# Deeper first-pass rings for normalisation input and convolution bands in idle FFN slots, with band sends split into parts and a rebalanced first normalisation

A Trainium2 kernel in raw Bass, reviewed for correctness before it was run.

## The reference

~~~python
import numpy as np
import jax
import jax.numpy as jnp
def _softmax(x, axis=-1):
    return jax.nn.softmax(x, axis=axis)
def _gelu(x):
    return jax.nn.gelu(x, approximate=True)
def _silu(x):
    return jax.nn.silu(x)
def _sigmoid(x):
    return jax.nn.sigmoid(x)
def _layernorm(x, axis=-1, eps=1e-5):
    m = jnp.mean(x, axis=axis, keepdims=True)
    v = jnp.var(x, axis=axis, keepdims=True)
    return (x - m) / jnp.sqrt(v + eps)
def _scatter_add(tgt, idx, src, axis=0):
    return tgt.at[idx].add(src)
def _segment_sum(src, seg, n):
    return jax.ops.segment_sum(src, seg, n)
kernel_name = 'mk_metaformer_d1_conv_nhwc96_1182cf'
def setup_inputs(seed: int = 0):
    np.random.seed(seed)
    _w = jnp.asarray
    def _rec_inputs():
        import jax
        import jax.numpy as jnp
        _gk = jax.random.key(seed)
        x = 0.0001108 + 1 * jax.random.normal(jax.random.fold_in(_gk, 1), (32, 112, 112, 96), jnp.float32)
        return x
    x = _rec_inputs()
    def _L0_conv_setup():
        import jax, jax.numpy as jnp
        import numpy as np
        CH = 96
        key = jax.random.key(seed)
        x = jax.random.normal(key, (32, 112, 112, CH), dtype=jnp.float32)
        base = jnp.array([[1.0, 0.0, -1.0], [0.0, 1.0, 0.0], [-1.0, 0.0, 1.0]], dtype=jnp.float32)
        kernel = jnp.tile(base[:, :, None, None], (1, 1, 1, CH))
        return {'x': x, 'kernel': kernel}
    _L0_conv_all = _L0_conv_setup()
    _L0_conv_in = {k: v for k, v in _L0_conv_all.items() if k in ('kernel', )}
    del _L0_conv_all
    def _L0_ffn_setup():
        import jax, jax.numpy as jnp
        import numpy as np
        def _float_quantize(x, exp_bits, man_bits):
            bias = 2 ** (exp_bits - 1) - 1
            _, e = jnp.frexp(x)
            e = e - 1
            e = jnp.maximum(e, 1 - bias)
            scale = jnp.exp2((e - man_bits).astype(x.dtype))
            q = jnp.round(x / scale) * scale
            max_val = jnp.asarray((2.0 - 2.0 ** (-man_bits)) * 2.0 ** bias, x.dtype)
            q = jnp.where(jnp.abs(q) > max_val, jnp.sign(q) * jnp.inf, q)
            return jnp.where(x == 0, jnp.zeros_like(x), q)
        EXP_MUL, MAN_MUL = (5, 2)
        EXP_ACC, MAN_ACC = (5, 10)
        q_mul = lambda x: _float_quantize(x, EXP_MUL, MAN_MUL)
        q_acc = lambda x: _float_quantize(x, EXP_ACC, MAN_ACC)
        def _qlinear(x, W, b):
            y = q_acc(jnp.einsum('bsk,nk->bsn', q_mul(x), q_mul(W)))
            return q_acc(y + q_mul(b))
        key = jax.random.key(seed)
        ks = jax.random.split(key, 5)
        n_embd, hidden = (96, 4 * 96)
        B, S = (16, 4096)
        s_in = 1.0 / np.sqrt(n_embd)
        s_h = 1.0 / np.sqrt(hidden)
        return {'x': jax.random.normal(ks[0], (B, S, n_embd), jnp.float32), 'W1': jax.random.normal(ks[1], (hidden, n_embd), jnp.float32) * s_in, 'b1': jax.random.normal(ks[2], (hidden,), jnp.float32) * s_in, 'W2': jax.random.normal(ks[3], (n_embd, hidden), jnp.float32) * s_h, 'b2': jax.random.normal(ks[4], (n_embd,), jnp.float32) * s_h}
    _L0_ffn_all = _L0_ffn_setup()
    _L0_ffn_in = {k: v for k, v in _L0_ffn_all.items() if k in ('W1', 'b1', 'W2', 'b2', )}
    del _L0_ffn_all
    return {
        "x": x,
        "L0_conv_kernel": _L0_conv_in["kernel"],
        "L0_ffn_W1": _L0_ffn_in["W1"],
        "L0_ffn_b1": _L0_ffn_in["b1"],
        "L0_ffn_W2": _L0_ffn_in["W2"],
        "L0_ffn_b2": _L0_ffn_in["b2"],
    }
def reference(x, L0_conv_kernel, L0_ffn_W1, L0_ffn_b1, L0_ffn_W2, L0_ffn_b2):
    import jax
    import jax.numpy as jnp
    def _L0_conv_ref(x, kernel):
        import jax, jax.numpy as jnp
        import numpy as np
        CH = 96
        y = jax.lax.conv_general_dilated(x, kernel, window_strides=(1, 1), padding='SAME', dimension_numbers=('NHWC', 'HWIO', 'NHWC'), feature_group_count=CH)
        return y + x
    def _L0_ffn_ref(x, W1, b1, W2, b2):
        import jax, jax.numpy as jnp
        import numpy as np
        def _float_quantize(x, exp_bits, man_bits):
            bias = 2 ** (exp_bits - 1) - 1
            _, e = jnp.frexp(x)
            e = e - 1
            e = jnp.maximum(e, 1 - bias)
            scale = jnp.exp2((e - man_bits).astype(x.dtype))
            q = jnp.round(x / scale) * scale
            max_val = jnp.asarray((2.0 - 2.0 ** (-man_bits)) * 2.0 ** bias, x.dtype)
            q = jnp.where(jnp.abs(q) > max_val, jnp.sign(q) * jnp.inf, q)
            return jnp.where(x == 0, jnp.zeros_like(x), q)
        EXP_MUL, MAN_MUL = (5, 2)
        EXP_ACC, MAN_ACC = (5, 10)
        q_mul = lambda x: _float_quantize(x, EXP_MUL, MAN_MUL)
        q_acc = lambda x: _float_quantize(x, EXP_ACC, MAN_ACC)
        def _qlinear(x, W, b):
            y = q_acc(jnp.einsum('bsk,nk->bsn', q_mul(x), q_mul(W)))
            return q_acc(y + q_mul(b))
        h = jax.nn.relu(_qlinear(x, W1, b1))
        y = _qlinear(h, W2, b2)
        return y
    def _gn(v, G=32, eps=1e-5):
        B_, H_, W_, C_ = v.shape
        g = v.reshape(B_, H_, W_, G, C_ // G)
        m = jnp.mean(g, axis=(1, 2, 4), keepdims=True)
        s = jnp.var(g, axis=(1, 2, 4), keepdims=True)
        return ((g - m) / jnp.sqrt(s + eps)).reshape(v.shape)
    def _ln_c(v, eps=1e-6):
        m = jnp.mean(v, axis=-1, keepdims=True)
        s = jnp.var(v, axis=-1, keepdims=True)
        return (v - m) / jnp.sqrt(s + eps)
    def _ln_t(v, eps=1e-5):
        m = jnp.mean(v, axis=-1, keepdims=True)
        s = jnp.var(v, axis=-1, keepdims=True)
        return (v - m) / jnp.sqrt(s + eps)
    def _to_tokens(v):
        B_, H_, W_, C_ = v.shape
        return v.reshape(B_, H_ * W_, C_)
    def _from_tokens(t, like):
        return t.reshape(like.shape)
    x = x + _L0_conv_ref(_ln_c(x), L0_conv_kernel)
    t = _to_tokens(x)
    t = t + _L0_ffn_ref(_ln_t(t), L0_ffn_W1, L0_ffn_b1, L0_ffn_W2, L0_ffn_b2)
    x = _from_tokens(t, x)
    return x
_drawn_inputs = setup_inputs
def setup_inputs(seed=0):
    import zlib
    import numpy as np
    out = dict(_drawn_inputs(seed))
    spreads = {}
    factors = {'L0_ffn_b2': 4.08}
    for name, (base, spread) in spreads.items():
        noise = np.random.default_rng([zlib.crc32(name.encode()), seed]).standard_normal(out[name].shape)
        drawn = base * np.exp(spread * noise) if base else spread * noise
        out[name] = jnp.asarray(drawn.astype(out[name].dtype))
    for name, factor in factors.items():
        out[name] = (out[name] * factor).astype(out[name].dtype)
    return out
~~~

## The kernel before

This version passed the check below.

~~~python
from contextlib import ExitStack
import concourse.bass as bass
from concourse import mybir
F32 = mybir.dt.float32
F16 = mybir.dt.float16
BF16 = mybir.dt.bfloat16
F8 = mybir.dt.float8e5
I16 = mybir.dt.int16
U16 = mybir.dt.uint16
ALU = mybir.AluOpType
ACT = mybir.ActivationFunctionType
DY = 3
DX = 3
PAIR = 2
CG = 1
TAPS = PAIR * DX
IMGS = 2
CW = 8
HALF = CW // 2
BAND_RING = 3
NORM_RING = 2
FFN_RING = 7
ACT_COLS = 6
EPS_C = 1e-6
EPS_T = 1e-5
ROUND8 = 2.0 ** 31
def metaformer(nc, x, conv_kernel, w1, b1, w2, b2, bands, out):
    B, H, W, C = x.shape
    HID = w1.shape[0]
    P = 128
    J = HID // P
    CHUNKS = W // CW
    UNIT = IMGS * CHUNKS
    GROUPS = C // PAIR
    NB = C * DX
    TOK = CW * H
    assert W % CW == 0 and C % PAIR == 0 and HID % P == 0 and HALF * H <= 512 and PAIR * IMGS * W <= 512
    assert B % IMGS == 0 and 2 * GROUPS % BAND_RING == 0
    assert 2 * UNIT % NORM_RING == 0 and 2 * UNIT % FFN_RING == 0
    with ExitStack() as ctx:
        def sb(name, shape, dt):
            return ctx.enter_context(nc.sbuf_tensor(name, shape, dt))
        def ps(name, shape, dt=F32):
            return ctx.enter_context(nc.psum_tensor(name, shape, dt))
        def sem(name):
            return ctx.enter_context(nc.semaphore(name))
        images = sb("images", [H, 2, IMGS, C, W], F32)
        xf = sb("xf", [P, FFN_RING, CW, C], F32)
        xn = sb("xn", [H, NORM_RING, CW, C], F32)
        band_ring = sb("band_ring", [H, BAND_RING, TAPS, H], F32)
        hid = sb("hid", [P, 2, J * TOK + P - H], F16)
        xt = sb("xt", [P, 2, TOK // 2], U16)
        xq = sb("xq", [H, 2, HALF, P], BF16)
        y = sb("y", [H, 2, CW, C], F16)
        w1t = sb("w1t", [C, HID], F16)
        w2t = sb("w2t", [P, J, C], F16)
        b1q = sb("b1q", [P, J], F32)
        b2q = sb("b2q", [H, C], F16)
        ident = sb("ident", [P, P], BF16)
        stats = sb("stats", [H, 2, 2, CW, 3], F32)
        std = sb("std", [H, 2, 2, CW], F32)
        rstd = sb("rstd", [H, 2, CW], F32)
        neg_mean = sb("neg_mean", [H, 2, CW], F32)
        eps = sb("eps", [H, 2], F32)
        conv_ps = ps("conv_ps", [P, 2, 512])
        hid_ps = ps("hid_ps", [P, 2, 2, 512])
        xt_ps = ps("xt_ps", [P, 1024], BF16)
        y_ps = ps("y_ps", [P, 512])
        rstd_t = xt_ps[0:H, 512:512 + 2 * CW].bitcast(F32)
        xq_8 = xq[:, :, :, :].bitcast(F8).rearrange("p b v (c o) -> p b v c o", o=2)
        xt_8 = xt[:, :, :].bitcast(F8).rearrange("p b (v h o) -> p b v o h", v=HALF, o=2)
        STAGED_FROM = UNIT
        QUARTERS = 4
        QGROUPS = GROUPS // QUARTERS
        QB = NB // QUARTERS
        band_stage = images[:, 1, :, :, :].rearrange("p i c w -> p (i c w)")[:, 0:2 * QB * H] \
            .rearrange("p (s g n h) -> p s g n h", s=2, g=QGROUPS, h=H)
        xf_flat = xf[:, :, :, :].rearrange("p r w c -> p (r w c)")
        free = [0]
        def staged(parts, n):
            a = xf_flat[0:parts, free[0]:free[0] + n]
            free[0] += n
            assert free[0] <= FFN_RING * CW * C
            return a
        ones = staged(H, 2 * H)
        PARTS = 3
        part_rows = [slice(32 * k, 32 * k + DY) for k in range(PARTS)]
        KP = 32 * (PARTS - 1) + DY
        shift = staged(KP, H).bitcast(BF16)
        is_centre = staged(KP, 1)
        taps_in = staged(KP, NB)
        taps = staged(KP, NB)
        part = staged(KP, NB).bitcast(BF16)[:, 0:NB]
        taps_16 = staged(KP, NB).bitcast(BF16)[:, 0:NB]
        w1f = staged(P, J * C).rearrange("p (j c) -> p j c", j=J)
        w2f = staged(C, HID)
        w_16 = staged(P, HID).bitcast(BF16)[:, 0:HID]
        w_8 = staged(P, HID).bitcast(F8)[:, 0:HID]
        b1_in = staged(P, J)
        b1_8 = staged(P, J).bitcast(F8)[:, 0:J]
        b2_in = staged(H, C)
        b2_8 = staged(H, C).bitcast(F8)[:, 0:C]
        SETUP_COLS = 4
        SETUPS = H // SETUP_COLS
        STEP_SETUPS = 5
        band_ps = [bank[0:H, 0:SETUP_COLS * QB] for bank in
                   (conv_ps[:, 0], conv_ps[:, 1], y_ps, *(hid_ps[:, k, u] for k in range(2) for u in range(2)))]
        BANKS = len(band_ps)
        w1_in, w2_in, small_in, taps_sem = sem("w1_in"), sem("w2_in"), sem("small_in"), sem("taps_in")
        consts = sem("consts")
        prep = sem("prep")
        w_mm, w_copied = sem("w_mm"), sem("w_copied")
        band_mm = sem("band_mm")
        band_col = [sem("band_col_dve"), sem("band_col_act")]
        bands_out = [sem(f"bands_out{i}") for i in range(QUARTERS)]
        xn_in = [sem(f"xn_in{i}") for i in range(NORM_RING)]
        xf_in = [sem(f"xf_in{i}") for i in range(FFN_RING)]
        x_out = [sem(f"x_out{i}") for i in range(FFN_RING)]
        band_in = [sem(f"band_in{i}") for i in range(BAND_RING)]
        conv_mm, conv_saved, with_conv = sem("conv_mm"), sem("conv_saved"), sem("with_conv")
        stats_t_done, std_t_done, rstd_t_done = sem("stats_t_done"), sem("std_t_done"), sem("rstd_t_done")
        stats_c_done, std_c_done, rstd_c_done = sem("stats_c_done"), sem("std_c_done"), sem("rstd_c_done")
        neg_done = sem("neg_done")
        normed = [sem("normed_act"), sem("normed_dve")]
        xq_done, xt_mm, xt_copied = sem("xq_done"), sem("xt_mm"), sem("xt_copied")
        hid_mm, hid_cast, hid_biased, hid_quant = sem("hid_mm"), sem("hid_cast"), sem("hid_biased"), sem("hid_quant")
        y_mm, y_cast, y_biased, summed = sem("y_mm"), sem("y_cast"), sem("y_biased"), sem("summed")
        LOOP = 2 * UNIT
        CONV_AT = -UNIT - 1
        NORM_AT = -LOOP - 2
        LOOP_AT = 5
        TOTAL = B * CHUNKS
        LAST = max(0, (TOTAL - LOOP - 4 - LOOP_AT) // LOOP)
        END = TOTAL + 3
        def ffn_in(t):
            return 0 <= t < TOTAL
        def norm_in(t):
            return 0 <= t + LOOP < TOTAL
        def conv_channels(t):
            m, k = divmod(t - CONV_AT, UNIT)
            return range(C * k // UNIT, C * (k + 1) // UNIT) if 0 <= m < B // IMGS else range(0)
        def saved_in(t, lo, hi):
            return [ch // PAIR for ch in conv_channels(t)[lo:hi] if ch % PAIR == PAIR - 1]
        def wait(eng, s, n):
            if not (isinstance(n, int) and n <= 0):
                eng.wait_ge(s, n)
        def chunk_at(e):
            k = e % CHUNKS
            return (e // UNIT) % 2, e // CHUNKS % IMGS, slice(CW * k, CW * k + CW)
        def dma_count(r, e, ring, per=LOOP):
            return (per // ring) * 16 * r + 16 * (e // ring + 1)
        def setups(c, t):
            n = STEP_SETUPS * (t - NORM_AT)
            return range(n, min(n + STEP_SETUPS, QUARTERS * SETUPS)) if c == t and n >= 0 else range(0)
        def run(eng, step):
            for c in range(NORM_AT - 1, LOOP_AT):
                step(0, c, c)
            if LAST:
                with eng.Fori(0, LAST) as r:
                    for c in range(LOOP_AT, LOOP_AT + LOOP):
                        step(r, c, c)
            for c in range(LOOP_AT, END - LOOP * LAST):
                step(LAST, c, LOOP * LAST + c)
        with nc.Block() as block:
            @block.gpsimd
            def _(pool):
                for i, v in enumerate((EPS_T, EPS_C)):
                    op = pool.memset(eps[:, i:i + 1], v)
                op.then_inc(consts, 1)
                pool.memset(ones, 1.0).then_inc(consts, 1)
                pool.memset(ident[:, :], 1.0).then_inc(consts, 1)
                pool.memset(shift, 0.0).then_inc(consts, 1)
                pool.memset(taps_16, 0.0).then_inc(consts, 1)
                pool.wait_ge(consts, 5)
                for k, rows in enumerate(part_rows):
                    if k:
                        pool.wait_ge(consts, 5 + 2 * k)
                    pool.affine_select(out=shift[rows, :], in_=ones[rows, :], pattern=[[1, 2 * H]],
                                       compare_op=ALU.is_equal, fill=0.0, base=-(H - 2),
                                       channel_multiplier=-1).then_inc(consts, 1)
                    pool.affine_select(out=is_centre[rows, :], in_=ones[rows, 0:1], pattern=[[1, 1]],
                                       compare_op=ALU.is_equal, fill=0.0, base=1,
                                       channel_multiplier=-1).then_inc(consts, 1)
                pool.wait_ge(consts, 11)
                pool.affine_select(out=ident[:, :], in_=ident[:, :], pattern=[[1, P]], compare_op=ALU.is_equal,
                                   fill=0.0, base=0, channel_multiplier=-1).then_inc(consts, 1)
                pool.memset(xq[:, :, :, C:P], 0.0).then_inc(consts, 1)
                pool.memset(hid[:, :, J * TOK:], 0.0).then_inc(consts, 1)
                def add_conv(r, e):
                    b, i, cols = chunk_at(e)
                    if e % UNIT == 0:
                        wait(pool, conv_saved, GROUPS * (2 * r + e // UNIT + 1))
                    pool.wait_ge(xf_in[e % FFN_RING], dma_count(r, e, FFN_RING))
                    x2 = xf[0:H, e % FFN_RING]
                    pool.tensor_tensor(x2, x2, images[:, b, i, :, cols].rearrange("p c w -> p w c"), ALU.add).then_inc(with_conv, 1)
                def add_ffn(r, e):
                    wait(pool, y_biased, LOOP * r + e + 1)
                    res = xf[0:H, e % FFN_RING]
                    pool.tensor_tensor(res, res, y[:, e % 2], ALU.add).then_inc(summed, CW)
                def step(r, c, t):
                    if ffn_in(t - 3):
                        add_ffn(r, c - 3)
                    if ffn_in(t + 2):
                        add_conv(r, c + 2)
                run(pool, step)
            @block.sync
            def _(sp):
                for rows in part_rows:
                    sp.dma_start(taps_in[rows, :].rearrange("p (d c) -> p d c", d=DX),
                                 conv_kernel.rearrange("y x i c -> y x (i c)")).then_inc(taps_sem, 16)
                sp.dma_start(w1f, w1.rearrange("(j p) c -> p j c", p=P)).then_inc(w1_in, 16)
                with nc.allow_non_contiguous_dma(reason="384 biases, once"):
                    sp.dma_start(b1_in[:, :], b1.rearrange("(j p) -> p j", p=P)).then_inc(small_in, 16)
                sp.dma_start(b2_in, b2.rearrange("(a c) -> a c", a=1).broadcast_to([H, C])).then_inc(small_in, 16)
                sp.dma_start(w2f, w2).then_inc(w2_in, 16)
                def chunk_of(dram, r, e):
                    n, cols = e // CHUNKS, chunk_at(e)[2]
                    if isinstance(r, int):
                        return dram[2 * IMGS * r + n, :, cols, :]
                    return dram[bass.ds(2 * IMGS * r + n, 1), :, cols, :].rearrange("b h w c -> (b h) w c")
                def load_xf(r, e):
                    sp.dma_start(xf[0:H, e % FFN_RING], chunk_of(x, r, e)).then_inc(xf_in[e % FFN_RING], 16)
                def store(r, e):
                    wait(sp, summed, CW * (LOOP * r + e + 1))
                    sp.dma_start(chunk_of(out, r, e), xf[0:H, e % FFN_RING]).then_inc(x_out[e % FFN_RING], 16)
                def load_xn(r, n):
                    for s in normed:
                        wait(sp, s, LOOP * r + n - NORM_RING + 1)
                    sp.dma_start(xn[:, n % NORM_RING], chunk_of(x, r, n)).then_inc(xn_in[n % NORM_RING], 16)
                def load_bands(r, c, t):
                    for ch in conv_channels(t):
                        if ch % PAIR == 0:
                            n = GROUPS * ((c - CONV_AT) // UNIT) + ch // PAIR
                            wait(sp, conv_mm, 2 * GROUPS * r + n - BAND_RING + 1)
                            sp.dma_start(band_ring[:, n % BAND_RING], bands[ch // PAIR]) \
                                .then_inc(band_in[n % BAND_RING], 16)
                def step(r, c, t):
                    if norm_in(t + 3):
                        load_xn(r, c + 3 + LOOP)
                    if ffn_in(t + 3):
                        wait(sp, x_out[(c + 3) % FFN_RING], dma_count(r, c + 3 - FFN_RING, FFN_RING))
                    if ffn_in(t - 3):
                        store(r, c - 3)
                    if ffn_in(t + 3):
                        load_xf(r, c + 3)
                    if t + 2 == CONV_AT:
                        for s in bands_out:
                            sp.wait_ge(s, 16)
                    load_bands(r, c + 2, t + 2)
                run(sp, step)
                for i in range(FFN_RING):
                    sp.wait_ge(x_out[i], dma_count(0, TOTAL - 1 - (TOTAL - 1 - i) % FFN_RING, FFN_RING))
            @block.tensor
            def _(pe):
                pe.wait_ge(consts, 14)
                pe.wait_ge(prep, 2)
                for j in range(J):
                    mm = pe.matmul(hid_ps[0:C, 0, 0, P * j:P * j + P], w_16[:, C * j:C * j + C], ident[:, :],
                                   start=True, stop=True)
                mm.then_inc(w_mm, 1)
                pe.wait_ge(prep, 4)
                for j in range(J):
                    mm = pe.matmul(hid_ps[:, 1, 0, C * j:C * j + C], w_16[0:C, P * j:P * j + P], ident[0:C, 0:C],
                                   start=True, stop=True)
                mm.then_inc(w_mm, 1)
                pe.wait_ge(prep, 31)
                pe.wait_ge(w_copied, 2)
                def build(n):
                    q, i = divmod(n, SETUPS)
                    if n >= BANKS:
                        pe.wait_ge(band_col[(n - BANKS) % 2], (n - BANKS) // 2 + 1)
                    for a in range(SETUP_COLS):
                        h = SETUP_COLS * i + a
                        mm = pe.matmul(band_ps[n % BANKS][:, QB * a:QB * (a + 1)], shift[:, H - 1 - h:2 * H - 1 - h],
                                       taps_16[:, QB * q:QB * (q + 1)], start=True, stop=True)
                    mm.then_inc(band_mm, 1)
                def to_channels(r, e):
                    wait(pe, xq_done, LOOP * r + e + 1)
                    wait(pe, xt_copied, LOOP * r + e)
                    for v in range(HALF):
                        mm = pe.matmul(xt_ps[:, H * v:H * v + H], xq[:, e % 2, v, :], ident[0:H, 0:H],
                                       start=True, stop=True, is_transpose=True)
                    mm.then_inc(xt_mm, 1)
                def ffn1_may_start(r, e):
                    wait(pe, xt_copied, LOOP * r + e + 1)
                    wait(pe, hid_cast, J * (LOOP * r + e))
                def ffn1_may_end(r, e):
                    wait(pe, hid_cast, J * (LOOP * r + e) + J - 2)
                def ffn1(r, e, j):
                    k = (J * e + j) % 2
                    for u in range(2):
                        mm = pe.matmul(hid_ps[:, k, u, 0:HALF * H], w1t[:, P * j:P * j + P],
                                       xt_8[0:C, e % 2, HALF // 2 * u:HALF // 2 * (u + 1)], start=True, stop=True)
                    mm.then_inc(hid_mm, 1)
                def ffn2(r, e, u, at_last=None):
                    n = 2 * (LOOP * r + e) + u
                    if u == 0:
                        wait(pe, hid_quant, LOOP * r + e + 1)
                    wait(pe, y_cast, n)
                    for w in range(HALF):
                        tok = (HALF * u + w) * H
                        for j in range(J):
                            if w == HALF - 1 and j == J - 1 and at_last:
                                at_last()
                            mm = pe.matmul(y_ps[:, C * w:C * w + C], hid[:, e % 2, TOK * j + tok:TOK * j + tok + P],
                                           w2t[:, j, :], start=(j == 0), stop=(j == J - 1))
                    mm.then_inc(y_mm, 1)
                def conv(r, c, t, ch, at_last=None):
                    m = (c - CONV_AT) // UNIT
                    g, i = divmod(ch, PAIR)
                    n = GROUPS * m + g
                    if i == 0:
                        if g == 0:
                            if t == CONV_AT:
                                for s in band_col:
                                    pe.wait_ge(s, QUARTERS * SETUPS // 2)
                            for s in normed:
                                wait(pe, s, LOOP * r + UNIT * (m + 1))
                        wait(pe, conv_saved, 2 * GROUPS * r + n - 1)
                        pe.wait_ge(band_in[n % BAND_RING], dma_count(r, n, BAND_RING, 2 * GROUPS))
                    dst = conv_ps[0:H, n % 2, IMGS * W * i:IMGS * W * (i + 1)].rearrange("p (m w) -> p m w", m=IMGS)
                    for dx in (1, 0, 2):
                        if dx == 2 and at_last:
                            at_last()
                        lo, hi = max(0, 1 - dx), min(W, W + 1 - dx)
                        mm = pe.matmul(dst[:, :, lo:hi], band_ring[:, n % BAND_RING, PAIR * dx + i, :],
                                       images[:, m % 2, :, ch, lo + dx - 1:hi + dx - 1], start=(dx == 1),
                                       stop=(dx == 2), skip_group_check=True)
                    if i == PAIR - 1:
                        mm.then_inc(conv_mm, 1)
                def convs(r, c, t, lo, hi, at_last=None):
                    chans = conv_channels(t)[lo:hi]
                    for ch in chans:
                        conv(r, c, t, ch, at_last if ch == chans[-1] else None)
                    if at_last and not len(chans):
                        at_last()
                def step(r, c, t):
                    for n in setups(c, t):
                        build(n)
                    if ffn_in(t - 1):
                        to_channels(r, c - 1)
                    convs(r, c, t, 1, 3, (lambda: ffn1_may_start(r, c - 1)) if ffn_in(t - 1) else None)
                    if ffn_in(t - 1):
                        ffn1(r, c - 1, 0)
                    convs(r, c, t, 3, C)
                    if ffn_in(t - 2):
                        ffn2(r, c - 2, 0, (lambda: ffn1_may_end(r, c - 1)) if ffn_in(t - 1) else None)
                    elif ffn_in(t - 1):
                        ffn1_may_end(r, c - 1)
                    if ffn_in(t - 1):
                        ffn1(r, c - 1, 1)
                        ffn1(r, c - 1, 2)
                    convs(r, c + 1, t + 1, 0, 1)
                    if ffn_in(t - 2):
                        ffn2(r, c - 2, 1)
                run(pe, step)
            @block.scalar
            def _(act):
                act.wait_ge(w_mm, 1)
                nc.scalar.activation(w1t[:, :], hid_ps[0:C, 0, 0, 0:HID], ACT.Identity).then_inc(w_copied, 1)
                act.wait_ge(w_mm, 2)
                nc.scalar.activation(w2t[:, :, :], hid_ps[:, 1, 0, 0:J * C].rearrange("p (j c) -> p j c", j=J),
                                     ACT.Identity).then_inc(w_copied, 1)
                def build(n):
                    q, i = divmod(n, SETUPS)
                    act.wait_ge(band_mm, n + 1)
                    if q >= 2 and i == 1:
                        act.wait_ge(bands_out[q - 2], 16)
                    nc.scalar.activation(band_stage[:, q % 2, :, :, SETUP_COLS * i:SETUP_COLS * (i + 1)],
                                         band_ps[n % BANKS].rearrange("p (h g n) -> p g n h", h=SETUP_COLS, n=TAPS),
                                         ACT.Identity).then_inc(band_col[1], 1)
                def send(q):
                    for s in band_col:
                        act.wait_ge(s, SETUPS // 2 * (q + 1))
                    act.dma_start(bands[QGROUPS * q:QGROUPS * (q + 1)].rearrange("g h n k -> h g n k"),
                                  band_stage[:, q % 2]).then_inc(bands_out[q], 16)
                def copy_xt(r, e):
                    wait(act, xt_mm, LOOP * r + e + 1)
                    nc.scalar.activation(xt[:, e % 2], xt_ps[:, 0:TOK // 2].bitcast(U16),
                                         ACT.Identity).then_inc(xt_copied, 1)
                def cast_hid(r, e, j):
                    k = (J * e + j) % 2
                    wait(act, hid_mm, J * (LOOP * r + e) + j + 1)
                    if j == 0:
                        wait(act, y_mm, 2 * (LOOP * r + e) - 2)
                    nc.scalar.activation(hid[:, e % 2, TOK * j:TOK * (j + 1)].rearrange("p (u n) -> p u n", u=2),
                                         hid_ps[:, k, :, 0:HALF * H], ACT.Identity).then_inc(hid_cast, 1)
                def cast_y(r, e, u):
                    n = 2 * (LOOP * r + e) + u
                    wait(act, y_mm, n + 1)
                    if u == 0:
                        wait(act, summed, CW * (LOOP * r + e - 1))
                    nc.scalar.activation(y[:, e % 2, HALF * u:HALF * u + HALF, :],
                                         y_ps[0:H, 0:HALF * C].rearrange("p (w c) -> p w c", c=C),
                                         ACT.Identity).then_inc(y_cast, 1)
                def normalise(r, n, lo, hi):
                    b, i, cols = chunk_at(n)
                    if lo == 0:
                        wait(act, neg_done, LOOP * r + n + 1)
                        wait(act, with_conv, LOOP * r + n - LOOP + 1)
                        if n == STAGED_FROM:
                            for s in bands_out:
                                act.wait_ge(s, 16)
                    for w in range(lo, hi):
                        op = nc.scalar.activation(images[:, b, i, :, cols.start + w], xn[:, n % NORM_RING, w, :],
                                                  ACT.Identity, bias=neg_mean[:, n % 2, w:w + 1],
                                                  scale=rstd[:, n % 2, w:w + 1])
                    if hi == ACT_COLS:
                        op.then_inc(normed[0], 1)
                def save_conv(r, c, t, lo, hi):
                    m = (c - CONV_AT) // UNIT
                    for g in saved_in(t, lo, hi):
                        n = GROUPS * m + g
                        wait(act, conv_mm, 2 * GROUPS * r + n + 1)
                        nc.scalar.activation(
                            images[:, m % 2, :, PAIR * g:PAIR * (g + 1), :].rearrange("p i c w -> p c i w"),
                            conv_ps[0:H, n % 2, 0:PAIR * IMGS * W].rearrange("p (c i w) -> p c i w", c=PAIR,
                                                                             i=IMGS),
                            ACT.Identity).then_inc(conv_saved, 1)
                def root_t(r, e):
                    wait(act, stats_t_done, LOOP * r + e + 1)
                    nc.scalar.activation(std[:, e % 2, 0, :], stats[:, e % 2, 0, :, 2], ACT.Sqrt,
                                         bias=eps[:, 0:1], scale=1.0 / C).then_inc(std_t_done, 1)
                def root_c(r, n):
                    wait(act, stats_c_done, LOOP * r + n + 1)
                    nc.scalar.activation(std[:, n % 2, 1, :], stats[:, n % 2, 1, :, 2], ACT.Sqrt,
                                         bias=eps[:, 1:2], scale=1.0 / C).then_inc(std_c_done, 1)
                def step(r, c, t):
                    for n in setups(c, t):
                        if n % 2:
                            build(n)
                        if n % SETUPS == SETUPS - 1:
                            send(n // SETUPS)
                    if ffn_in(t - 3):
                        cast_y(r, c - 3, 1)
                    if ffn_in(t - 1):
                        copy_xt(r, c - 1)
                    if norm_in(t + 1):
                        normalise(r, c + 1 + LOOP, 0, ACT_COLS // 2)
                    save_conv(r, c, t, 0, 1)
                    if norm_in(t + 1):
                        normalise(r, c + 1 + LOOP, ACT_COLS // 2, ACT_COLS)
                    if ffn_in(t - 1):
                        cast_hid(r, c - 1, 0)
                    save_conv(r, c, t, 1, 2)
                    save_conv(r, c, t, 3, C)
                    if ffn_in(t + 1):
                        root_t(r, c + 1)
                    save_conv(r, c, t, 2, 3)
                    if ffn_in(t - 2):
                        cast_y(r, c - 2, 0)
                    if norm_in(t + 2):
                        root_c(r, c + 2 + LOOP)
                    if ffn_in(t - 1):
                        cast_hid(r, c - 1, 1)
                        cast_hid(r, c - 1, 2)
                run(act, step)
            @block.vector
            def _(dve):
                dve.wait_ge(w1_in, 16)
                dve.tensor_copy(w_8[:, 0:J * C], w1f.rearrange("p j c -> p (j c)"),
                                saturate=False).then_inc(prep, 1)
                dve.wait_ge(prep, 1)
                dve.tensor_copy(w_16[:, 0:J * C], w_8[:, 0:J * C]).then_inc(prep, 1)
                dve.wait_ge(w_mm, 1)
                dve.wait_ge(w2_in, 16)
                dve.tensor_copy(w_8[0:C, :], w2f, saturate=False).then_inc(prep, 1)
                dve.wait_ge(prep, 3)
                dve.tensor_copy(w_16[0:C, :], w_8[0:C, :]).then_inc(prep, 1)
                dve.wait_ge(taps_sem, 16 * PARTS)
                dve.wait_ge(consts, 14)
                for rows in part_rows:
                    tv = taps[rows, :].rearrange("p (g d i) -> p d g i", d=DX, i=PAIR)
                    ti = taps_in[rows, :].rearrange("p (d g i) -> p d g i", d=DX, i=PAIR)
                    lo = GROUPS // 2
                    for d in range(DX):
                        for half in range(2):
                            gs = slice(lo * half, lo * (half + 1))
                            if d == 1:
                                op = dve.tensor_scalar(tv[:, d, gs], ti[:, d, gs], is_centre[rows, :], None, ALU.add)
                            else:
                                op = dve.tensor_copy(tv[:, d, gs], ti[:, d, gs])
                            op.then_inc(prep, 1)
                steps = 4 + 2 * DX * PARTS
                for k in range(PARTS):
                    dve.wait_ge(prep, steps)
                    for rows in part_rows[k:]:
                        dst = taps_16 if rows is part_rows[k] else part
                        dve.tensor_copy(dst[rows, :], taps[rows, :]).then_inc(prep, 1)
                        steps += 1
                    dve.wait_ge(prep, steps)
                    for rows in part_rows[k + 1:]:
                        dve.tensor_tensor(taps[rows, :], taps[rows, :], part[rows, :], ALU.subtract).then_inc(prep, 1)
                        steps += 1
                dve.wait_ge(small_in, 32)
                dve.tensor_copy(b1_8[:, :], b1_in[:, :], saturate=False).then_inc(prep, 1)
                dve.tensor_copy(b2_8, b2_in, saturate=False).then_inc(prep, 1)
                dve.wait_ge(prep, 33)
                dve.tensor_copy(b1q[:, :], b1_8[:, :]).then_inc(prep, 1)
                dve.tensor_copy(b2q[:, :], b2_8).then_inc(prep, 1)
                def build(n):
                    q, i = divmod(n, SETUPS)
                    dve.wait_ge(band_mm, n + 1)
                    if q >= 2 and i == 0:
                        dve.wait_ge(bands_out[q - 2], 16)
                    dve.tensor_copy(band_stage[:, q % 2, :, :, SETUP_COLS * i:SETUP_COLS * (i + 1)],
                                    band_ps[n % BANKS].rearrange("p (h g n) -> p g n h", h=SETUP_COLS, n=TAPS)) \
                        .then_inc(band_col[0], 1)
                def add_bias(r, e, j):
                    wait(dve, hid_cast, J * (LOOP * r + e) + j + 1)
                    part_j = hid[:, e % 2, TOK * j:TOK * (j + 1)]
                    dve.tensor_scalar(part_j, part_j, b1q[:, j:j + 1], None, ALU.add).then_inc(hid_biased, 1)
                def quantise(r, e):
                    wait(dve, hid_biased, J * (LOOP * r + e) + J)
                    bits = hid[:, e % 2, 0:J * TOK]
                    dve.tensor_scalar(bits.bitcast(U16), bits.bitcast(I16), ROUND8, -ROUND8, ALU.add,
                                      ALU.add).then_inc(hid_quant, 1)
                def moments(i, e, src):
                    for w in range(0, CW, 2):
                        op = dve.bn_stats(stats[:, e % 2, i, w:w + 2, :].rearrange("p w s -> p (w s)"),
                                          src[:, w:w + 2, :].rearrange("p w c -> p c w"))
                    return op
                def statistics_t(r, e):
                    wait(dve, with_conv, LOOP * r + e + 1)
                    wait(dve, xq_done, LOOP * r + e - 1)
                    moments(0, e, xf[0:H, e % FFN_RING]).then_inc(stats_t_done, 1)
                def statistics_c(r, n):
                    for s in normed:
                        wait(dve, s, LOOP * r + n - 1)
                    dve.wait_ge(xn_in[n % NORM_RING], dma_count(r, n, NORM_RING))
                    moments(1, n, xn[:, n % NORM_RING]).then_inc(stats_c_done, 1)
                def add_y_bias(r, e):
                    wait(dve, y_cast, 2 * (LOOP * r + e) + 2)
                    dve.tensor_tensor(y[:, e % 2], y[:, e % 2], b2q[:, :].unsqueeze(1).broadcast_to([H, CW, C]),
                                      ALU.add).then_inc(y_biased, 1)
                def invert_t(r, e):
                    wait(dve, xt_copied, LOOP * r + e)
                    wait(dve, std_t_done, LOOP * r + e + 1)
                    dve.reciprocal(rstd_t, std[:, e % 2, 0]).then_inc(rstd_t_done, 1)
                def invert_c(r, n):
                    wait(dve, std_c_done, LOOP * r + n + 1)
                    dve.reciprocal(rstd[:, n % 2], std[:, n % 2, 1]).then_inc(rstd_c_done, 1)
                def negate_mean(r, n):
                    wait(dve, rstd_c_done, LOOP * r + n + 1)
                    dve.scalar_tensor_tensor(out=neg_mean[:, n % 2, :], in0=stats[:, n % 2, 1, :, 1], scalar=-1.0,
                                             in1=rstd[:, n % 2], op0=ALU.mult, op1=ALU.mult).then_inc(neg_done, 1)
                def scale(r, e):
                    for w in range(CW):
                        op = dve.scalar_tensor_tensor(
                            out=xq_8[:, e % 2, w // 2, 0:C, w % 2], in0=xf[0:H, e % FFN_RING, w, :],
                            scalar=stats[:, e % 2, 0, w, 1:2], in1=rstd_t[:, w:w + 1].broadcast_to([H, C]),
                            op0=ALU.subtract, op1=ALU.mult, saturate=False)
                    op.then_inc(xq_done, 1)
                def normalise(r, n):
                    b, i, cols = chunk_at(n)
                    wait(dve, with_conv, LOOP * r + n - LOOP + 1)
                    if n == STAGED_FROM:
                        for s in bands_out:
                            dve.wait_ge(s, 16)
                    for w in range(ACT_COLS, CW):
                        op = dve.tensor_scalar(images[:, b, i, :, cols.start + w], xn[:, n % NORM_RING, w, :],
                                               stats[:, n % 2, 1, w, 1:2], rstd[:, n % 2, w:w + 1],
                                               ALU.subtract, ALU.mult)
                    op.then_inc(normed[1], 1)
                def step(r, c, t):
                    if norm_in(t + 1):
                        invert_c(r, c + 1 + LOOP)
                    if ffn_in(t - 2):
                        add_bias(r, c - 2, 0)
                    if norm_in(t + 1):
                        negate_mean(r, c + 1 + LOOP)
                        normalise(r, c + 1 + LOOP)
                    if ffn_in(t - 2):
                        add_bias(r, c - 2, 1)
                        add_bias(r, c - 2, 2)
                    if ffn_in(t - 3):
                        add_y_bias(r, c - 3)
                    if ffn_in(t - 2):
                        quantise(r, c - 2)
                    if ffn_in(t):
                        invert_t(r, c)
                    if ffn_in(t + 1):
                        statistics_t(r, c + 1)
                    if ffn_in(t):
                        wait(dve, rstd_t_done, LOOP * r + c + 1)
                    if norm_in(t + 2):
                        statistics_c(r, c + 2 + LOOP)
                    for n in setups(c, t):
                        if n % 2 == 0:
                            build(n)
                    if ffn_in(t):
                        scale(r, c)
                run(dve, step)
_INS = ["x", "L0_conv_kernel", "L0_ffn_W1", "L0_ffn_b1", "L0_ffn_W2", "L0_ffn_b2"]
def kernel(**inputs):
    import numpy as np
    import concourse.bacc as bacc
    from concourse.bass_utils import run_bass_kernel_spmd
    nc = bacc.Bacc("TRN2", target_bir_lowering=False, num_devices=1,
                   dynamic_dma_scratch_size=1024)
    arrays, args = {}, []
    for name in _INS:
        a = np.ascontiguousarray(inputs[name])
        arrays[f"in_{name}"] = a
        args.append(nc.dram_tensor(f"in_{name}", a.shape, mybir.dt.from_np(a.dtype), kind="ExternalInput").ap())
    H, C = inputs["x"].shape[1], inputs["x"].shape[3]
    bands = nc.dram_tensor("bands", (C // CG // 2, H, TAPS * CG, H), F32, kind="Internal").ap()
    out = nc.dram_tensor("out", inputs["x"].shape, F32, kind="ExternalOutput").ap()
    metaformer(nc, *args, bands, out)
    r = run_bass_kernel_spmd(nc, [arrays], core_ids=[0])
    return r.results[0]["out"]
~~~

## The change

The change shortens the prologue, before the FFN pipeline needs its seven `xf` slots. The first 28 normalisation chunks use a four-deep input ring (two `xn` slots plus `xf` slots 5 and 6), and the first convolution uses a six-deep band ring (three `band_ring` slots plus `xf` slots 1 to 3). Each quarter of the bands is sent to DRAM in four DMAs spread over steps, and consumers wait per quarter instead of for all of them. The two staging halves now sit in separate images, so overwriting each one waits only for its own quarters, and ScalarE takes five columns instead of six during the first unit.

~~~diff
--- before.py
+++ after.py
@@ -19,9 +19,12 @@
 HALF = CW // 2
 BAND_RING = 3
 NORM_RING = 2
 FFN_RING = 7
+FIRST_NORM_RING = 4
+FIRST_BAND_RING = 6
 ACT_COLS = 6
+FIRST_ACT_COLS = 5
 EPS_C = 1e-6
 EPS_T = 1e-5
 ROUND8 = 2.0 ** 31
 def metaformer(nc, x, conv_kernel, w1, b1, w2, b2, bands, out):
@@ -36,8 +39,10 @@
     TOK = CW * H
     assert W % CW == 0 and C % PAIR == 0 and HID % P == 0 and HALF * H <= 512 and PAIR * IMGS * W <= 512
     assert B % IMGS == 0 and 2 * GROUPS % BAND_RING == 0
     assert 2 * UNIT % NORM_RING == 0 and 2 * UNIT % FFN_RING == 0
+    assert FIRST_NORM_RING % NORM_RING == 0 and GROUPS % FIRST_BAND_RING == 0
+    assert TAPS * H <= CW * C and 1 + FIRST_BAND_RING - BAND_RING <= FFN_RING - FIRST_NORM_RING + NORM_RING
     with ExitStack() as ctx:
         def sb(name, shape, dt):
             return ctx.enter_context(nc.sbuf_tensor(name, shape, dt))
         def ps(name, shape, dt=F32):
@@ -68,31 +73,32 @@
         y_ps = ps("y_ps", [P, 512])
         rstd_t = xt_ps[0:H, 512:512 + 2 * CW].bitcast(F32)
         xq_8 = xq[:, :, :, :].bitcast(F8).rearrange("p b v (c o) -> p b v c o", o=2)
         xt_8 = xt[:, :, :].bitcast(F8).rearrange("p b (v h o) -> p b v o h", v=HALF, o=2)
-        STAGED_FROM = UNIT
         QUARTERS = 4
+        STAGED_AT = {UNIT: (0, 2), UNIT + CHUNKS: (1, 3)}
         QGROUPS = GROUPS // QUARTERS
         QB = NB // QUARTERS
-        band_stage = images[:, 1, :, :, :].rearrange("p i c w -> p (i c w)")[:, 0:2 * QB * H] \
-            .rearrange("p (s g n h) -> p s g n h", s=2, g=QGROUPS, h=H)
+        band_stage = images[:, 1, :, :, :].rearrange("p s c w -> p s (c w)")[:, :, 0:QB * H] \
+            .rearrange("p s (g n h) -> p s g n h", g=QGROUPS, h=H)
         xf_flat = xf[:, :, :, :].rearrange("p r w c -> p (r w c)")
         free = [0]
         def staged(parts, n):
             a = xf_flat[0:parts, free[0]:free[0] + n]
             free[0] += n
-            assert free[0] <= FFN_RING * CW * C
+            assert free[0] <= (FFN_RING - FIRST_NORM_RING + NORM_RING) * CW * C
             return a
         ones = staged(H, 2 * H)
         PARTS = 3
         part_rows = [slice(32 * k, 32 * k + DY) for k in range(PARTS)]
         KP = 32 * (PARTS - 1) + DY
         shift = staged(KP, H).bitcast(BF16)
         is_centre = staged(KP, 1)
+        taps_16 = staged(KP, NB).bitcast(BF16)[:, 0:NB]
+        assert free[0] <= CW * C
         taps_in = staged(KP, NB)
         taps = staged(KP, NB)
         part = staged(KP, NB).bitcast(BF16)[:, 0:NB]
-        taps_16 = staged(KP, NB).bitcast(BF16)[:, 0:NB]
         w1f = staged(P, J * C).rearrange("p (j c) -> p j c", j=J)
         w2f = staged(C, HID)
         w_16 = staged(P, HID).bitcast(BF16)[:, 0:HID]
         w_8 = staged(P, HID).bitcast(F8)[:, 0:HID]
@@ -101,8 +107,9 @@
         b2_in = staged(H, C)
         b2_8 = staged(H, C).bitcast(F8)[:, 0:C]
         SETUP_COLS = 4
         SETUPS = H // SETUP_COLS
+        SENDS = 4
         STEP_SETUPS = 5
         band_ps = [bank[0:H, 0:SETUP_COLS * QB] for bank in
                    (conv_ps[:, 0], conv_ps[:, 1], y_ps, *(hid_ps[:, k, u] for k in range(2) for u in range(2)))]
         BANKS = len(band_ps)
@@ -112,12 +119,12 @@
         w_mm, w_copied = sem("w_mm"), sem("w_copied")
         band_mm = sem("band_mm")
         band_col = [sem("band_col_dve"), sem("band_col_act")]
         bands_out = [sem(f"bands_out{i}") for i in range(QUARTERS)]
-        xn_in = [sem(f"xn_in{i}") for i in range(NORM_RING)]
+        xn_in = [sem(f"xn_in{i}") for i in range(FIRST_NORM_RING)]
         xf_in = [sem(f"xf_in{i}") for i in range(FFN_RING)]
         x_out = [sem(f"x_out{i}") for i in range(FFN_RING)]
-        band_in = [sem(f"band_in{i}") for i in range(BAND_RING)]
+        band_in = [sem(f"band_in{i}") for i in range(FIRST_BAND_RING)]
         conv_mm, conv_saved, with_conv = sem("conv_mm"), sem("conv_saved"), sem("with_conv")
         stats_t_done, std_t_done, rstd_t_done = sem("stats_t_done"), sem("std_t_done"), sem("rstd_t_done")
         stats_c_done, std_c_done, rstd_c_done = sem("stats_c_done"), sem("std_c_done"), sem("rstd_c_done")
         neg_done = sem("neg_done")
@@ -148,8 +155,35 @@
             k = e % CHUNKS
             return (e // UNIT) % 2, e // CHUNKS % IMGS, slice(CW * k, CW * k + CW)
         def dma_count(r, e, ring, per=LOOP):
             return (per // ring) * 16 * r + 16 * (e // ring + 1)
+        def norm_place(n):
+            if n < UNIT:
+                k = n % FIRST_NORM_RING
+                return xn[:, k] if k < NORM_RING else xf[0:H, FFN_RING - FIRST_NORM_RING + k]
+            return xn[:, n % NORM_RING]
+        def act_cols(n):
+            return FIRST_ACT_COLS if n < UNIT else ACT_COLS
+        def norm_arrival(r, n):
+            if n < UNIT:
+                return xn_in[n % FIRST_NORM_RING], 16 * (n // FIRST_NORM_RING + 1)
+            k = n % NORM_RING
+            fewer = UNIT // NORM_RING - len(range(k, UNIT, FIRST_NORM_RING))
+            return xn_in[k], dma_count(r, n, NORM_RING) - 16 * fewer
+        def norm_place_free(r, n):
+            return LOOP * r + n - (FIRST_NORM_RING if n < UNIT else NORM_RING) + 1
+        def band_place(first, n):
+            if first:
+                k = n % FIRST_BAND_RING
+                return band_ring[:, k] if k < BAND_RING else \
+                    xf[0:H, 1 + k - BAND_RING].rearrange("p w c -> p (w c)")[:, 0:TAPS * H] \
+                    .rearrange("p (n h) -> p n h", n=TAPS)
+            return band_ring[:, n % BAND_RING]
+        def band_arrival(first, r, n):
+            if first:
+                return band_in[n % FIRST_BAND_RING], 16 * (n // FIRST_BAND_RING + 1)
+            fewer = GROUPS // BAND_RING - GROUPS // FIRST_BAND_RING
+            return band_in[n % BAND_RING], dma_count(r, n, BAND_RING, 2 * GROUPS) - 16 * fewer
         def setups(c, t):
             n = STEP_SETUPS * (t - NORM_AT)
             return range(n, min(n + STEP_SETUPS, QUARTERS * SETUPS)) if c == t and n >= 0 else range(0)
         def run(eng, step):
@@ -224,29 +258,32 @@
                     wait(sp, summed, CW * (LOOP * r + e + 1))
                     sp.dma_start(chunk_of(out, r, e), xf[0:H, e % FFN_RING]).then_inc(x_out[e % FFN_RING], 16)
                 def load_xn(r, n):
                     for s in normed:
-                        wait(sp, s, LOOP * r + n - NORM_RING + 1)
-                    sp.dma_start(xn[:, n % NORM_RING], chunk_of(x, r, n)).then_inc(xn_in[n % NORM_RING], 16)
+                        wait(sp, s, norm_place_free(r, n))
+                    sp.dma_start(norm_place(n), chunk_of(x, r, n)).then_inc(norm_arrival(r, n)[0], 16)
                 def load_bands(r, c, t):
                     for ch in conv_channels(t):
                         if ch % PAIR == 0:
                             n = GROUPS * ((c - CONV_AT) // UNIT) + ch // PAIR
-                            wait(sp, conv_mm, 2 * GROUPS * r + n - BAND_RING + 1)
-                            sp.dma_start(band_ring[:, n % BAND_RING], bands[ch // PAIR]) \
-                                .then_inc(band_in[n % BAND_RING], 16)
+                            first = t < CONV_AT + UNIT
+                            if first and n % QGROUPS == 0:
+                                sp.wait_ge(bands_out[n // QGROUPS], 16 * SENDS)
+                            ring = FIRST_BAND_RING if first or t == c and n < GROUPS + BAND_RING else BAND_RING
+                            wait(sp, conv_mm, 2 * GROUPS * r + n - ring + 1)
+                            sp.dma_start(band_place(first, n), bands[ch // PAIR]) \
+                                .then_inc(band_arrival(first, r, n)[0], 16)
                 def step(r, c, t):
+                    if t == c and 1 <= t + 3 <= FIRST_BAND_RING - BAND_RING:
+                        sp.wait_ge(conv_mm, GROUPS - FIRST_BAND_RING + BAND_RING + t + 3)
                     if norm_in(t + 3):
                         load_xn(r, c + 3 + LOOP)
                     if ffn_in(t + 3):
                         wait(sp, x_out[(c + 3) % FFN_RING], dma_count(r, c + 3 - FFN_RING, FFN_RING))
                     if ffn_in(t - 3):
                         store(r, c - 3)
                     if ffn_in(t + 3):
                         load_xf(r, c + 3)
-                    if t + 2 == CONV_AT:
-                        for s in bands_out:
-                            sp.wait_ge(s, 16)
                     load_bands(r, c + 2, t + 2)
                 run(sp, step)
                 for i in range(FFN_RING):
                     sp.wait_ge(x_out[i], dma_count(0, TOTAL - 1 - (TOTAL - 1 - i) % FFN_RING, FFN_RING))
@@ -316,15 +353,15 @@
                                     pe.wait_ge(s, QUARTERS * SETUPS // 2)
                             for s in normed:
                                 wait(pe, s, LOOP * r + UNIT * (m + 1))
                         wait(pe, conv_saved, 2 * GROUPS * r + n - 1)
-                        pe.wait_ge(band_in[n % BAND_RING], dma_count(r, n, BAND_RING, 2 * GROUPS))
+                        pe.wait_ge(*band_arrival(t < CONV_AT + UNIT, r, n))
                     dst = conv_ps[0:H, n % 2, IMGS * W * i:IMGS * W * (i + 1)].rearrange("p (m w) -> p m w", m=IMGS)
                     for dx in (1, 0, 2):
                         if dx == 2 and at_last:
                             at_last()
                         lo, hi = max(0, 1 - dx), min(W, W + 1 - dx)
-                        mm = pe.matmul(dst[:, :, lo:hi], band_ring[:, n % BAND_RING, PAIR * dx + i, :],
+                        mm = pe.matmul(dst[:, :, lo:hi], band_place(t < CONV_AT + UNIT, n)[:, PAIR * dx + i, :],
                                        images[:, m % 2, :, ch, lo + dx - 1:hi + dx - 1], start=(dx == 1),
                                        stop=(dx == 2), skip_group_check=True)
                     if i == PAIR - 1:
                         mm.then_inc(conv_mm, 1)
@@ -364,17 +401,19 @@
                 def build(n):
                     q, i = divmod(n, SETUPS)
                     act.wait_ge(band_mm, n + 1)
                     if q >= 2 and i == 1:
-                        act.wait_ge(bands_out[q - 2], 16)
+                        act.wait_ge(bands_out[q - 2], 16 * SENDS)
                     nc.scalar.activation(band_stage[:, q % 2, :, :, SETUP_COLS * i:SETUP_COLS * (i + 1)],
                                          band_ps[n % BANKS].rearrange("p (h g n) -> p g n h", h=SETUP_COLS, n=TAPS),
                                          ACT.Identity).then_inc(band_col[1], 1)
-                def send(q):
-                    for s in band_col:
-                        act.wait_ge(s, SETUPS // 2 * (q + 1))
-                    act.dma_start(bands[QGROUPS * q:QGROUPS * (q + 1)].rearrange("g h n k -> h g n k"),
-                                  band_stage[:, q % 2]).then_inc(bands_out[q], 16)
+                def send(q, k):
+                    if k == 0:
+                        for s in band_col:
+                            act.wait_ge(s, SETUPS // 2 * (q + 1))
+                    lo, hi = QGROUPS * k // SENDS, QGROUPS * (k + 1) // SENDS
+                    act.dma_start(bands[QGROUPS * q + lo:QGROUPS * q + hi].rearrange("g h n k -> h g n k"),
+                                  band_stage[:, q % 2, lo:hi]).then_inc(bands_out[q], 16)
                 def copy_xt(r, e):
                     wait(act, xt_mm, LOOP * r + e + 1)
                     nc.scalar.activation(xt[:, e % 2], xt_ps[:, 0:TOK // 2].bitcast(U16),
                                          ACT.Identity).then_inc(xt_copied, 1)
@@ -397,16 +436,16 @@
                     b, i, cols = chunk_at(n)
                     if lo == 0:
                         wait(act, neg_done, LOOP * r + n + 1)
                         wait(act, with_conv, LOOP * r + n - LOOP + 1)
-                        if n == STAGED_FROM:
-                            for s in bands_out:
-                                act.wait_ge(s, 16)
+                        for q in STAGED_AT.get(n, ()):
+                            act.wait_ge(bands_out[q], 16 * SENDS)
+                    hi = min(hi, act_cols(n))
                     for w in range(lo, hi):
-                        op = nc.scalar.activation(images[:, b, i, :, cols.start + w], xn[:, n % NORM_RING, w, :],
+                        op = nc.scalar.activation(images[:, b, i, :, cols.start + w], norm_place(n)[:, w, :],
                                                   ACT.Identity, bias=neg_mean[:, n % 2, w:w + 1],
                                                   scale=rstd[:, n % 2, w:w + 1])
-                    if hi == ACT_COLS:
+                    if hi == act_cols(n):
                         op.then_inc(normed[0], 1)
                 def save_conv(r, c, t, lo, hi):
                     m = (c - CONV_AT) // UNIT
                     for g in saved_in(t, lo, hi):
@@ -428,10 +467,12 @@
                 def step(r, c, t):
                     for n in setups(c, t):
                         if n % 2:
                             build(n)
-                        if n % SETUPS == SETUPS - 1:
-                            send(n // SETUPS)
+                    for q in range(QUARTERS):
+                        k = t - NORM_AT - (SETUPS * (q + 1) - 1) // STEP_SETUPS
+                        if c == t and 0 <= k < SENDS:
+                            send(q, k)
                     if ffn_in(t - 3):
                         cast_y(r, c - 3, 1)
                     if ffn_in(t - 1):
                         copy_xt(r, c - 1)
@@ -501,9 +542,9 @@
                 def build(n):
                     q, i = divmod(n, SETUPS)
                     dve.wait_ge(band_mm, n + 1)
                     if q >= 2 and i == 0:
-                        dve.wait_ge(bands_out[q - 2], 16)
+                        dve.wait_ge(bands_out[q - 2], 16 * SENDS)
                     dve.tensor_copy(band_stage[:, q % 2, :, :, SETUP_COLS * i:SETUP_COLS * (i + 1)],
                                     band_ps[n % BANKS].rearrange("p (h g n) -> p g n h", h=SETUP_COLS, n=TAPS)) \
                         .then_inc(band_col[0], 1)
                 def add_bias(r, e, j):
@@ -526,10 +567,10 @@
                     moments(0, e, xf[0:H, e % FFN_RING]).then_inc(stats_t_done, 1)
                 def statistics_c(r, n):
                     for s in normed:
                         wait(dve, s, LOOP * r + n - 1)
-                    dve.wait_ge(xn_in[n % NORM_RING], dma_count(r, n, NORM_RING))
-                    moments(1, n, xn[:, n % NORM_RING]).then_inc(stats_c_done, 1)
+                    dve.wait_ge(*norm_arrival(r, n))
+                    moments(1, n, norm_place(n)).then_inc(stats_c_done, 1)
                 def add_y_bias(r, e):
                     wait(dve, y_cast, 2 * (LOOP * r + e) + 2)
                     dve.tensor_tensor(y[:, e % 2], y[:, e % 2], b2q[:, :].unsqueeze(1).broadcast_to([H, CW, C]),
                                       ALU.add).then_inc(y_biased, 1)
@@ -553,13 +594,12 @@
                     op.then_inc(xq_done, 1)
                 def normalise(r, n):
                     b, i, cols = chunk_at(n)
                     wait(dve, with_conv, LOOP * r + n - LOOP + 1)
-                    if n == STAGED_FROM:
-                        for s in bands_out:
-                            dve.wait_ge(s, 16)
-                    for w in range(ACT_COLS, CW):
-                        op = dve.tensor_scalar(images[:, b, i, :, cols.start + w], xn[:, n % NORM_RING, w, :],
+                    for q in STAGED_AT.get(n, ()):
+                        dve.wait_ge(bands_out[q], 16 * SENDS)
+                    for w in range(act_cols(n), CW):
+                        op = dve.tensor_scalar(images[:, b, i, :, cols.start + w], norm_place(n)[:, w, :],
                                                stats[:, n % 2, 1, w, 1:2], rstd[:, n % 2, w:w + 1],
                                                ALU.subtract, ALU.mult)
                     op.then_inc(normed[1], 1)
                 def step(r, c, t):
~~~

## The check

The check is the build for the chip, then a run in the instruction-level simulator with its race detector on. The run must end, and the outputs must be finite and agree with the reference within bounds. The ways it can end:

A. it passes
B. a data race: two accesses to the same memory (SBUF, PSUM or DRAM) that nothing orders, a PSUM bank conflict among them
C. a semaphore race: a wait that different increments can meet, or an increment or clear that is not ordered with a wait and can change what the wait sees
D. deadlock or hang: instructions wait on each other for ever, whether the build finds the cycle, the simulator stops, or the run times out
E. NaN or inf turns up in an output or on the way
F. wrong values: finite, but they differ from the reference by more than the check allows
G. a read of memory that was never written or still holds another tile's data, or an access out of bounds
H. the build refuses the kernel: no space, an operand or instruction that the hardware rules do not allow, or a check of the builder such as low-precision accumulation
I. the chip stops the program with an error

## The review, before the run

Numbers used: UNIT=28, LOOP=56, GROUPS=48, QGROUPS=12, CONV_AT=-29, NORM_AT=-58. The unrolled prologue covers c=-59..4.

**Staged constants against the borrowed `xf` slots.** One slot is 768 elements. `ones`, `shift`, `is_centre` and the moved `taps_16` end at 625, inside slot 0. All staging ends at 3127, inside slot 4. Slots 5 and 6 are therefore free for chunks from the start.

Bands overwrite slots 1 to 3 after `bands_out[0]` reaches 64. That follows DVE builds, which come after every DVE setup copy in program order (the `b1q` and `b2q` copies included). It also follows `w_mm` and `w_copied` for PE's reads of `w_16`. PE still reads `shift` and `taps_16` for later quarters, but only in slot 0. Slot 0 is loaded at SP t=-3, after `bands_out[3]` was awaited for band 36 at t=-10.

**First bands against `load_xf`.** Slots 1, 2 and 3 last hold bands 45, 46 and 47. The added wait is `GROUPS - FIRST_BAND_RING + BAND_RING + t + 3`, which gives 46, 47 and 48 at t=-2, -1 and 0. Those are the values needed before xf chunks 1, 2 and 3. PE reaches them in steps -3 and -2, from bands SP issued by t=-4, so there is no cycle. The old code already waited for 47 at t=-3.

**Band ring hand-over.** Bands 48, 49 and 50 replace 42, 43 and 44. With ring 6 they wait for `conv_mm` 43, 44 and 45. Band 51 uses ring 3 and waits for 49, so band 48 is consumed. In the Fori body t equals c, but n is at least 62 there, so the ring-6 exception cannot fire. Arrival: the first pass gives each semaphore 8 loads. `fewer` is 16-8=8, so band 48 waits for 16·17-128=144, which is nine loads.

**Norm ring hand-over.** `norm_place_free` is n-3 below 28 and n-1 after. Chunk 28 replaces chunk 24 with `normed` at least 27; chunk 29 replaces 25 with at least 28. `fewer` is 14-7=7 for both slots, so chunk 28 waits for 240-112=128, eight loads. Chunks 26 and 27 leave slots 5 and 6 long before xf loads 5 and 6; `load_xn` at t=2 has already waited for `normed` 60. No two DMAs on one ring semaphore are in flight together.

**Band staging.** A quarter needs 72·112=8064 of an image's 10752 elements. Even quarters sit in image 0 of buffer 1, odd ones in image 1. `STAGED_AT` makes chunk 28 wait for quarters 0 and 2 and chunk 42 for 1 and 3, on both writing engines. Builds of quarter q wait for 64 from q-2 on both DVE and ACT.

**Sends.** Quarters start at setup steps 5, 11, 16 and 22, each with four sends of three groups, giving 4·16=64. Every wait asks for the full 64. Quarter 2 builds begin at step 11, after quarter 0's last send at step 8. Quarter 3 begins at step 16, after step 14. The k=0 send waits for both copy engines, and later sends follow it in ACT order. SP waits on each quarter before reading its bands.

**Columns.** The second ACT call clips hi to 5, matches `act_cols(n)` and increments `normed[0]` once. DVE covers columns 5 to 7. Later chunks are unchanged. Moving one column between two fp32 forms of the same normalisation is negligible.

**Shapes and build.** The band view takes 672 of 768 elements as [112, 6, 112]. All new asserts hold, and no SBUF is added. Symbolic subtraction in waits was already used.

Least trust: the reuse of `xf` slots 1 to 3, which depends on both the setup chain and the three `conv_mm` waits. Both chains close.

Chances: A 91%, B 3%, C 1%, D 2%, E 0.5%, F 1%, G 0.5%, H 1%, I 0%.

Forecast: A

## The result

The version passed the check. It also gave the right result on a Trainium2 chip.

## Which parts matter

Each of these was run through the same check:

- the change without its part at lines 234 to 326 (from `wait(sp, conv_mm, 2 * GROUPS * r + n - BAND_RING + 1)`) of the kernel before: failed with a semaphore race ("SemaphoreRace: SP (I-989) waits for semaphore $113 bands_out2 >= 16, which can be met by Activation (I-14704) (incremented it to 16) and also by Activation (I-14748) (incremented it to 64): on hardware the wait may pass after either.")

## Why

The change holds because each reused place has a wait, and each wait uses the number that the new schedule reaches.

**Split sends.** Each quarter now issues four DMAs on one semaphore, and every consumer asks for all of them: `sp.wait_ge(bands_out[n // QGROUPS], 16 * SENDS)` is 64. One run decides this place. With the lines 234 to 326 part left out, SP kept the old wait of 16 and the check reported a semaphore race, because `bands_out2 >= 16` could be met by the increment to 16 or the one to 64. With four sends in flight, 16 does not say that bands 24 to 35 are in DRAM.

The code also explains why quarter 2 is the one named. At SP t=-31, `load_xn` for chunk 28 has waited for `normed` 27. On DVE and ACT that lies behind the quarter 2 and 3 builds, which waited for 64 on quarters 0 and 1. Nothing ordered before SP's wait had asked for 64 on quarter 2, the next in SP's loop over `bands_out`.

**Send positions.** In an ACT step the build loop comes before the send loop. ACT's build 57 is in setup step 11 and waits for all of quarter 0's sends, which are in steps 5 to 8, so they are ahead of it. With seven sends, the last would sit after that build in step 11. ACT would then wait for a send that it had not issued, and hang (not run).

**Band ring hand-over.** Bands 48, 49 and 50 replace 42, 43 and 44, and wait for `conv_mm` 43, 44 and 45. Band 51 replaces band 48, and the bound `n < GROUPS + BAND_RING` returns it to ring 3, so it waits for 49. With ring 6 it would wait only for 46 and could overwrite a band still to be read (not run). `fewer` is 8, so band 48's arrival is 272 − 128 = 144, the ninth load. Without the subtraction, PE would wait for 272 at band 48. SP's later loads wait for `conv_mm` from PE, so the run would stop (not run).

**Norm ring hand-over.** Chunk 28 takes the slot of chunk 24 after `normed` 27. Its arrival is 240 − 112 = 128, eight loads on that semaphore.

**Bands in `xf` slots 1 to 3.** They last hold bands 45, 46 and 47. The new SP wait gives `conv_mm` 46, 47 and 48 before xf chunks 1, 2 and 3. A second order exists. At SP t=-2, `load_xn` waits for `normed` 56, so ACT has normalised chunk 55. ACT did that after its step -3 `save_conv` of group 45, which waits for `conv_mm` 46. At t=-1, `normed` 57 implies `with_conv` 1, hence `conv_saved` 48. Whether the check would pass without the explicit wait was not run.

**Setup data.** `shift` and `taps_16` end at element 625, inside slot 0. The first band written to slot 1 is band 3, at SP t=-29. It follows the quarter 0 wait, and also `load_xn`'s wait for `normed` 29, which is behind ACT's last build.

**Staging halves.** Even quarters lie in image 0 and odd ones in image 1, each using 8064 of 10752 elements. `STAGED_AT` makes chunks 28 and 42 wait for exactly those quarters on both writers.

The one partial run leaves out the SP and PE part together, and its message concerns one SP wait in it. The other places rest on the counts above and on the whole version passing. No timing is shown, so the shorter prologue is unmeasured here.

## On a chip

The version gave the right result on a Trainium2 chip, which agrees with the simulator, but one right run does not prove that every access is ordered. The Trainium skill's page "DMA: Bandwidth & Descriptors" says that DMAs in flight on one semaphore can fill each other's count, and that for one DMA only the full 16 means that all its data has landed; the code's waits for 64 ask for the full total of the four sends.

## The review in hindsight

The forecast was right. The deciding step was to treat the split sends as a change of count and follow it to every consumer: "giving 4·16=64. Every wait asks for the full 64." The run with the SP and PE part left out failed at exactly that number, with SP still waiting for 16.

The hand-over arithmetic (144 for band 48, 128 for chunk 28, `conv_mm` 49 for band 51) also stands up when recounted.

One judgement was too narrow. The review said that reuse of `xf` slots 1 to 3 "depends on both the setup chain and the three `conv_mm` waits". In the code, `load_xn`'s wait on `normed`, ahead of `load_xf` in the same SP step, already implies 46 at t=-2 and 48 at t=-1, through ACT's `save_conv` and `with_conv`. That made the place safer than stated and did not affect the forecast. The place that the partial run shows to be fragile, the `bands_out` threshold, was checked but not ranked as the riskiest.

## What to carry to other kernels

When one DMA is split into several on the same semaphore, find every wait on it on every engine and check it against the full total: with SP's waits left at 16 of 64, the one on `bands_out2` was reported as a semaphore race. The skill's DMA page gives the reason: an intermediate value does not tell which bytes have landed. Where a ring has a different depth in its first pass, recount with real numbers both the reuse wait and the arrival count at the hand-over, as was done here for bands 48 to 51 and chunks 28 and 29.
